# A change to a kernel

A Trainium2 kernel in raw Bass. Each change is traced through the code before it is run; then its result is given, and at the end why.

## The inputs

From the reference program:

~~~python
kernel_name = 'mk_seq_preln_d2_jaxref_r8_48e5ea'
~~~

The reference program's inputs, by name, type and shape:

~~~text
L0_attn_x: float32 [2, 1024, 256]
L0_attn_ln_q_g: float32 [256]
L0_attn_ln_q_b: float32 [256]
L0_attn_Wq: float32 [256, 256]
L0_attn_bq: float32 [256]
L0_attn_ln_kv_g: float32 [256]
L0_attn_ln_kv_b: float32 [256]
L0_attn_Wkv: float32 [256, 512]
L0_attn_bkv: float32 [512]
L0_attn_ln_h_g: float32 [16]
L0_attn_ln_h_b: float32 [16]
L0_attn_Wo: float32 [256, 256]
L0_attn_bo: float32 [256]
L0_ffn_w_router: float32 [64, 256]
L0_ffn_wg: float32 [64, 256, 176]
L0_ffn_wv: float32 [64, 256, 176]
L0_ffn_wo: float32 [64, 176, 256]
L0_ffn_swg: float32 [256, 176]
L0_ffn_swv: float32 [256, 176]
L0_ffn_swo: float32 [176, 256]
L1_attn_w_q_a: float32 [256, 192]
L1_attn_q_a_ln_w: float32 [192]
L1_attn_w_q_b: float32 [192, 3072]
L1_attn_w_kv_a: float32 [256, 128]
L1_attn_kv_a_ln_w: float32 [64]
L1_attn_w_kv_b: float32 [64, 4096]
L1_attn_w_o: float32 [2048, 256]
L1_ffn_W1: float32 [1024, 256]
L1_ffn_W2: float32 [256, 1024]
L1_ffn_W3: float32 [1024, 256]
~~~

## The kernel

This version passes the check below. Parts that the changes do not touch are left out, as marked.

~~~python
from contextlib import ExitStack
import numpy as np
import concourse.bass as bass
from concourse import mybir
ALU = mybir.AluOpType
ACT = mybir.ActivationFunctionType
AX = mybir.AxisListType
F32 = mybir.dt.float32
BF16 = mybir.dt.bfloat16
F32R = mybir.dt.float32r
U32 = mybir.dt.uint32
P = 128
B, S, D = 2, 1024, 256
T = B * S // P
TB = S // P
DK = D // P
# ... lines 17 to 24 left out
def reuse(eng, used, t, depth, per=1):
# ... lines 26 to 49 left out
class Mem:
    def __init__(self, nc, ctx, suffix=""):
        self.nc, self.ctx, self.suffix, self.sems = nc, ctx, suffix, []
    def sb(self, name, shape, dt=F32):
        return self.ctx.enter_context(self.nc.sbuf_tensor(name + self.suffix, shape, dt))
    def ps(self, name, shape, dt=F32):
        return self.ctx.enter_context(self.nc.psum_tensor(name + self.suffix, shape, dt))
    def sem(self, name):
        self.sems.append(self.nc.alloc_semaphore(name))
# ... lines 59 to 62 left out
def sems(m, prefix, names):
    return {n: m.sem(f"{prefix}_{n}") for n in names.split()}
# ... lines 65 to 109 left out
def three_passes(pe, out, terms):
    n = 0
    for a_head, a_rest, b_head, b_rest in terms:
        for a, b in ((a_head, b_head), (a_head, b_rest), (a_rest, b_head)):
            i = pe.matmul(out, a, b, start=n == 0, stop=n == 3 * len(terms) - 1)
            n += 1
    return i
# ... lines 117 to 242 left out
def l0_project(nc, m, c, x, mean_var, rstd, norm_var, slots, zero, cleared, w_qkv, bias_qkv, g_h, b_h, rot, qT, kT, v, duplicated):
    NH = 2 * H0
    with ExitStack() as ctx:
# ... lines 246 to 285 left out
        with nc.Block() as block:
# ... lines 287 to 379 left out
            def _(act):
# ... lines 381 to 411 left out
                def evacuate(b, t, u):
                    for i in range(4):
# ... lines 414 to 416 left out
                        act.activation(dst, turn_ps[0:ROWS0, i], ACT.Copy).then_inc(evacuated, 1)
# ... lines 418 to 494 left out
def l0_attend(nc, m, c, qT, kT, v, att, duplicated):
# ... lines 496 to 502 left out
    with ExitStack() as ctx:
# ... lines 504 to 540 left out
        with nc.Block() as block:
# ... lines 542 to 614 left out
            def _(dve):
# ... lines 616 to 618 left out
                def parts(g):
# ... lines 620 to 627 left out
                    dve.scalar_tensor_tensor(rest[:, :], row_max[:, :], -1.0, shift[:, 0, :], ALU.mult,
                                             ALU.subtract).then_inc(r_done, 1)
# ... lines 630 to 632 left out
                    dve.tensor_tensor(shift[:, 2, :], rest[:, :], shift[:, 1, :], ALU.subtract).then_inc(parts_done, 1)
# ... lines 634 to 660 left out
            def _(act):
# ... lines 662 to 667 left out
                def copy_shift(g):
# ... lines 669 to 671 left out
                    act.activation(shift_rows[0:QK0, :], t_bf[0:QK0, 0:P], ACT.Copy).then_inc(sh_copied, 1)
                def copy_out(g, qh):
                    act.wait_ge(pv_done, g * 16 + (FREE_W + 8 * qh + 8))
                    act.wait_ge(oT_done, g * 2 + (FREE_T + qh - 1))
                    act.activation(outT[:, qh, :], o_ps[:, :], ACT.Copy).then_inc(o_copied, 1)
# ... lines 677 to 710 left out
def l0_output(nc, m, c, a, att, x_dram, x):
    with ExitStack() as ctx:
# ... lines 713 to 715 left out
        y_ps = l.ps("y_ps", [P, 2, 512])
# ... lines 717 to 719 left out
        joined, turned, copied, y_done, added, w_loaded, x_loaded = (m.sem(f"l0o_{s}") for s in (
            "joined", "turned", "copied", "y_done", "added", "w_loaded", "x_loaded"))
        with nc.Block() as block:
            @block.sync
            def _(sp):
                sp.dma_start(w_o[:, :, :], a["L0_attn_Wo"].rearrange("(k p) n -> p k n", p=P)).then_inc(w_loaded, 16)
                sp.dma_start(bias_o[0:1, :], a["L0_attn_bo"][None, :]).then_inc(w_loaded, 16)
# ... lines 727 to 735 left out
            def _(pe):
                def turn(t):
                    reuse(pe, copied, t, 2)
                    pe.wait_ge(joined, t + 1)
                    for k in range(DK):
                        i = pe.transpose(turn_ps[:, t % 2, k * P:(k + 1) * P], att_now[:, t % 2, k * P:(k + 1) * P],
                                         c.ident[:, :])
                    i.then_inc(turned, 1)
                turn(0)
                pe.wait_ge(w_loaded, 32)
                for t in range(T):
# ... lines 747 to 752 left out
                    pe.matmul(y_ps[:, t % 2, 0:D], c.ones_row[0:1, :], bias_o[0:1, :], start=False, stop=True
                              ).then_inc(y_done, 1)
            @block.scalar
            def _(act):
                for t in range(T):
                    act.wait_ge(turned, t + 1)
                    reuse(act, y_done, t, 2)
                    act.activation(attT[:, t % 2], turn_ps[:, t % 2, 0:D].rearrange("p (k n) -> p k n", k=DK),
                                   ACT.Copy).then_inc(copied, 1)
            @block.vector
            def _(dve):
                dve.wait_ge(x_loaded, 16)
                for t in range(T):
                    dve.wait_ge(y_done, t + 1)
                    dve.tensor_tensor(x[:, t, :], x[:, t, :], y_ps[:, t % 2, 0:D], ALU.add).then_inc(added, 1)
# ... lines 768 to 798 left out
NE, TOPK, FE = 64, 6, 176
FE2 = FE - P
VC = 192
WC = VC + FE
SLOTS = 256
OVER0 = NE * SLOTS
NOVER = max(k + min(13 * k, (T * P * TOPK - 257 * k) // P) for k in range(1, T * P * TOPK // 257 + 1))
ROWS = OVER0 + NOVER * P
QUAD = 4
# ... lines 808 to 814 left out
def load_expert(eng, wgv, wo, sem, g, v, o):
    eng.dma_start(wgv[:, :, 0:FE], g.rearrange("(k p) n -> p k n", p=P)).then_inc(sem, 16)
    eng.dma_start(wgv[:, :, VC:WC], v.rearrange("(k p) n -> p k n", p=P)).then_inc(sem, 16)
    eng.dma_start(wo[:, 0, :], o[0:P, :]).then_inc(sem, 16)
    eng.dma_start(wo[0:FE2, 1, :], o[P:FE, :]).then_inc(sem, 16)
LOADS = 4 * 16
def expert_up(pe, wgv, xT, out):
    for j in range(3):
        w = min(P, WC - j * P)
        for k in range(DK):
            i = pe.matmul(out[j][0:w], wgv[:, k, j * P:j * P + w], xT[:, k, :], start=k == 0, stop=k == DK - 1)
    return i
def expert_gate(act, up, gate, sem):
    act.activation(gate[:, 0, :], up[0], ACT.Silu).then_inc(sem, 1)
    act.activation(gate[0:FE2, 1, :], up[1][0:FE2], ACT.Silu).then_inc(sem, 1)
# ... lines 830 to 833 left out
def expert_down(pe, hid, wo, out, t):
    pe.matmul(out, hid[:, 0, t * P:(t + 1) * P], wo[:, 0, :], start=True, stop=False)
    return pe.matmul(out, hid[:, 1, t * P:(t + 1) * P], wo[:, 1, :], start=False, stop=True)
def moe_route(nc, m, c, a, xn, xT, slot, weight, over_table):
    CH = 4
    NCH = T // CH
    with ExitStack() as ctx:
# ... lines 841 to 861 left out
        before = l.sb("before", [P, T + 1, NE])
# ... lines 863 to 874 left out
        x_ps = l.ps("xm_ps", [P, 4, 512])
        r_ps = l.ps("rt_ps", [P, 2, 512])
        n_ps = l.ps("nt_ps", [P, 2, 512])
        d = sems(m, "rt", "loaded made lower_made x_turned x_copied wr_turned wr_copied log_done log_copied top_done "
# ... lines 879 to 881 left out
        with nc.Block() as block:
# ... lines 883 to 900 left out
            def _(pe):
# ... lines 902 to 906 left out
                for ch in range(NCH):
                    for k in range(DK):
# ... lines 909 to 912 left out
                        i.then_inc(d["x_turned"], 1)
                pe.wait_ge(d["wr_copied"], 1)
                for ch in range(NCH):
                    pe.wait_ge(d["x_copied"], DK * (ch + 1))
# ... lines 917 to 935 left out
            def _(act):
# ... lines 937 to 939 left out
                for ch in range(NCH):
                    for k in range(DK):
                        act.wait_ge(d["x_turned"], DK * ch + k + 1)
                        act.activation(xT[:, k, ch * 512:(ch + 1) * 512], x_ps[:, (ch * DK + k) % 4, :], ACT.Copy
                                       ).then_inc(d["x_copied"], 1)
# ... lines 945 to 949 left out
            def _(dve):
                def over_e(ap):
                    return ap.unsqueeze(2).to_broadcast([P, T, NE])
                def over_t(ap):
                    return ap.unsqueeze(1).to_broadcast([P, T, NE])
                for ch in range(NCH):
                    dve.wait_ge(d["log_done"], ch + 1)
                    dve.tensor_copy(logits[:, ch * CH:(ch + 1) * CH, :],
                                    r_ps[:, ch % 2, 0:CH * NE].rearrange("p (t e) -> p t e", t=CH)
# ... lines 959 to 967 left out
                dve.tensor_tensor(shifted[:, :, :], logits[:, :, :], over_e(top[:, :, 0]), ALU.subtract
                                  ).then_inc(d["shift_done"], 1)
                dve.tensor_tensor(top_sh[:, :, :], top[:, :, 0:TOPK],
                                  top[:, :, 0:1].to_broadcast([P, T, TOPK]), ALU.subtract).then_inc(d["tsh_done"], 1)
# ... lines 972 to 991 left out
                for t in range(T):
# ... lines 993 to 995 left out
                    dve.tensor_tensor(before[:, t + 1, :], before[:, t, :], n_ps[:, t // 8, t % 8 * NE:(t % 8 + 1) * NE],
                                      ALU.add).then_inc(d["before_done"], 1)
                dve.wait_ge(d["before_done"], T)
                dve.tensor_scalar(extra[:, :], before[:, T, :], -float(SLOTS), None, ALU.add).then_inc(d["extra_done"], 1)
                dve.wait_ge(d["extra_done"], 1)
                dve.tensor_tensor(over_cmp[:, :, :], extra[:, :].unsqueeze(2).to_broadcast([P, NE, 16]),
                                  iota_k[:, :].unsqueeze(1).to_broadcast([P, NE, 16]), ALU.is_gt
# ... lines 1003 to 1009 left out
                dve.tensor_tensor(jump[:, :], ends[:, :], tiles[:, :], ALU.subtract).then_inc(d["jump_done"], 1)
                dve.wait_ge(d["jump_done"], 1)
                dve.tensor_scalar(jump[:, :], jump[:, :], float(P), float(OVER0 - SLOTS), ALU.mult, ALU.add
                                  ).then_inc(d["jump_done"], 1)
                dve.wait_ge(d["jump_done"], 2)
                dve.scalar_tensor_tensor(jump[:, :], iota_e[:, :], -float(SLOTS), jump[:, :], ALU.mult, ALU.add
# ... lines 1016 to 1020 left out
                dve.tensor_scalar(owner[:, :], owner[:, :], float(NE - 1), None, ALU.min).then_inc(d["owner_done"], 1)
                dve.wait_ge(d["rank_done"], 2)
                dve.tensor_tensor(rank[:, :, :], r_ps[:, :, :].rearrange("p h (t e) -> p (h t) e", e=NE),
                                  before[:, 0:T, :], ALU.add).then_inc(d["rank_read"], 1)
                dve.wait_ge(d["rank_read"], 1)
                dve.tensor_scalar(beyond[:, :, :], rank[:, :, :], float(SLOTS), None, ALU.is_ge
# ... lines 1027 to 1031 left out
                dve.scalar_tensor_tensor(place[:, :, :], over_t(iota_e[:, :]), float(SLOTS), rank[:, :, :], ALU.mult,
# ... lines 1033 to 1041 left out
                    dve.wait_ge(d["chosen_done"], j + 1)
                    dve.tensor_reduce(slot_f[:, :, j], chosen[:, j % 2], AX.X, ALU.add).then_inc(d["slotf_done"], 1)
                dve.wait_ge(d["slotf_done"], TOPK)
                dve.tensor_copy(slot[:, :, :], slot_f[:, :, :])
                dve.wait_ge(d["row_done"], 1)
                dve.tensor_copy(over_table[0:1, 0:NOVER], x_ps[0:1, 0, 0:NOVER])
                dve.tensor_copy(over_table[0:1, NOVER:NOVER + 1], ends[0:1, NE - 1:NE])
def moe_scatter(nc, m, c, a, x, xn, xT, slot, slots, cleared, prepare):
    CH = 4
    NCH = T // CH
    with nc.Block() as block, ExitStack() as ctx:
        scattered = m.sem("scattered")
        @block.gpsimd
        def _(pool):
            pool.wait_ge(cleared, 16 * 8)
            for t in range(T):
                for j in range(TOPK):
                    pool.indirect_dma_start(slots, bass.IndirectOffsetOnAxis(ap=slot[:, t, j:j + 1], axis=0),
                                            xn[:, t, :], None).then_inc(scattered, 16)
            pool.wait_ge(scattered, 16 * T * TOPK)
        prepare(block)
        meet(block, m, "prepared")
        l = Mem(nc, ctx)
        wgv = l.sb("sh_wgv", [P, DK, WC])
        wo = l.sb("sh_wo", [P, 2, D])
        gate = l.sb("sh_gate", [P, 2, 512])
        hid = l.sb("sh_hid", [P, 2, 512])
        up_ps = l.ps("shup_ps", [P, 2, 3, 512])
        y_ps = l.ps("shy_ps", [P, 2, 512])
        d = sems(m, "sh", "loaded padded rows_cleared up_done gate_done hid_done y_done y_added")
        @block.sync
        def _(sp):
            sp.wait_ge(d["rows_cleared"], 1)
            load_expert(sp, wgv, wo, d["loaded"], a["L0_ffn_swg"], a["L0_ffn_swv"], a["L0_ffn_swo"])
        @block.tensor
        def _(pe):
            pe.wait_ge(d["loaded"], LOADS)
            pe.wait_ge(d["padded"], 1)
            def up(ch):
                reuse(pe, d["hid_done"], ch, 2)
                expert_up(pe, wgv, xT[:, :, ch * 512:(ch + 1) * 512], [up_ps[:, ch % 2, j, :] for j in range(3)]
                          ).then_inc(d["up_done"], 1)
            up(0)
            for ch in range(NCH):
                if ch + 1 < NCH:
                    up(ch + 1)
                pe.wait_ge(d["hid_done"], ch + 1)
                for t in range(CH):
                    n = ch * CH + t
                    reuse(pe, d["y_added"], n, 2)
                    expert_down(pe, hid, wo, y_ps[:, n % 2, 0:D], t).then_inc(d["y_done"], 1)
        @block.scalar
        def _(act):
            for ch in range(NCH):
                act.wait_ge(d["up_done"], ch + 1)
                if ch:
                    act.wait_ge(d["hid_done"], ch)
                expert_gate(act, [up_ps[:, ch % 2, j, :] for j in range(3)], gate, d["gate_done"])
        @block.vector
        def _(dve):
            dve.memset(wo[:, 1, :], 0.0).then_inc(d["rows_cleared"], 1)
            dve.memset(wgv[:, :, FE:VC], 0.0)
            dve.memset(hid[:, 1, :], 0.0).then_inc(d["padded"], 1)
            for ch in range(NCH):
                dve.wait_ge(d["gate_done"], 2 * ch + 2)
                if ch:
                    dve.wait_ge(d["y_done"], ch * CH)
                if ch == 0:
                    dve.wait_ge(d["padded"], 1)
                expert_hidden(dve, [up_ps[:, ch % 2, j, :] for j in range(3)], gate, hid).then_inc(d["hid_done"], 1)
                for t in range(ch * CH, ch * CH + CH):
                    dve.wait_ge(d["y_done"], t + 1)
                    dve.tensor_tensor(x[:, t, :], x[:, t, :], y_ps[:, t % 2, 0:D], ALU.add).then_inc(d["y_added"], 1)
def load_over(eng, a, slots, over_table, i, rows, wgv, wo, sem):
    own = eng.value_load(over_table[0:1, bass.ds(i, 1)], min_val=0, max_val=NE - 1)
    region = slots[OVER0:ROWS, :].rearrange("(e p) d -> e p d", p=P)
    eng.dma_start(rows, region[bass.ds(i, 1)].rearrange("o p d -> (o p) d")).then_inc(sem, 16)
    load_expert(eng, wgv, wo, sem, *(a[f"L0_ffn_w{s}"][bass.ds(own, 1)].rearrange("o r n -> (o r) n") for s in "gvo"))
def moe_experts(nc, m, c, a, slots, wgv, wo, bufs, over_table, over_rows, over_first, over_loaded):
    NG4 = NE // QUAD
# ... lines 1122 to 1130 stand in the diff
        y_ps = l.ps("ex_y_ps", [P, 2, D])
# ... lines 1132 to 1142 stand in the diff
            quad(NG4 - 1)
        def is_last(g):
# ... lines 1145 to 1150 stand in the diff
                def load(e, b):
                    sp.dma_start(rows[:, b], region[bass.ds(e, 1)].rearrange("o p t d -> p (o t) d")
# ... lines 1153 to 1196 stand in the diff
                                             c.ident[:, :])
# ... lines 1198 to 1237 stand in the diff
                        e = g * QUAD + b
                        act.wait_ge(d["up_done"], e + 1)
# ... lines 1240 to 1248 stand in the diff
                def copy_in(g, b):
                    e = g * QUAD + b
# ... lines 1251 to 1272 stand in the diff
    with ExitStack() as ctx:
        l = Mem(nc, ctx)
        xT = l.sb("orowsT", [P, QUAD, DK, P])
        gate = l.sb("ov_gate", [P, QUAD, 2, P])
        hid = l.sb("ov_hid", [P, QUAD, 2, P])
        out = l.sb("ov_out", [P, QUAD, D])
        up_ps = l.ps("ov_up_ps", [P, QUAD, 512])
        x_ps = l.ps("ov_x_ps", [P, QUAD, DK, P])
        y_ps = l.ps("ov_y_ps", [P, QUAD, D])
        d = sems(m, "ov", "hid_cleared x_turned x_copied up_done gate_done hid_done y_done y_copied stored out_free")
        region = slots[OVER0:ROWS, :].rearrange("(e p) d -> e p d", p=P)
        ROUND = LOADS + 16
        def up(b):
            return [up_ps[:, b, j * P:(j + 1) * P] for j in range(3)]
        def rounds(eng, quad):
            tiles = eng.value_load(over_table[0:1, NOVER:NOVER + 1], min_val=0, max_val=NOVER)
            with eng.Fori(0, NOVER // QUAD // 2) as pair:
                for q in range(2):
                    n = pair * 2 + q
                    with eng.If(n * QUAD < tiles):
                        quad(pair, n, q)
        with nc.Block() as block:
            @block.sync
            def _(sp):
                for u in range(QUAD, 2 * QUAD):
                    sp.sem_inc(loaded[u], ROUND)
                tiles = sp.value_load(over_table[0:1, NOVER:NOVER + 1], min_val=0, max_val=NOVER)
                with sp.Fori(1, NOVER // QUAD // 2) as pair:
                    for q in range(2):
                        n = pair * 2 + q
                        with sp.If(n * QUAD < tiles):
                            for b in range(QUAD):
                                u = (1 - q) * QUAD + b
                                sp.wait_ge(d["y_done"], n * QUAD + (FREE_Y - 2 * QUAD + b + 1))
                                load_over(sp, a, slots, over_table, n * QUAD + b, rows[:, u], wgv[:, u], wo[:, u],
                                          loaded[u])
                for u in range(2 * QUAD):
                    sp.wait_ge(loaded[u], ROUND)
            @block.tensor
            def _(pe):
                def quad(pair, n, q):
                    for b in range(QUAD):
                        u = (1 - q) * QUAD + b
                        pe.wait_ge(loaded[u], pair * ROUND + ROUND)
                        if b % 2 == 0:
                            pe.wait_ge(d["x_copied"], n * 2 + (b // 2 + 1))
                        for k in range(DK):
                            i = pe.transpose(x_ps[:, b, k, :], rows[:, u, k * P:(k + 1) * P], c.ident[:, :])
                        i.then_inc(d["x_turned"], 1)
                    for b in range(QUAD):
                        u = (1 - q) * QUAD + b
                        if b % 2 == 0:
                            pe.wait_ge(d["x_copied"], n * 2 + (b // 2 + 3))
                        pe.wait_ge(d["hid_done"], n * QUAD + (b + 1))
                        expert_up(pe, wgv[:, u], xT[:, b], up(b)).then_inc(d["up_done"], 1)
                    for b in range(QUAD):
                        u = (1 - q) * QUAD + b
                        pe.wait_ge(d["hid_done"], n * QUAD + (b + 1 + QUAD))
                        if b % 2 == 0:
                            pe.wait_ge(d["y_copied"], n * 2 + (b // 2 + 1))
                        expert_down(pe, hid[:, b], wo[:, u], y_ps[:, b, :], 0).then_inc(d["y_done"], 1)
                pe.sem_inc(d["y_done"], FREE_Y)
                pe.sem_inc(d["up_done"], QUAD)
                pe.wait_ge(first, QUAD * ROUND)
                rounds(pe, quad)
            @block.scalar
            def _(act):
                def quad(pair, n, q):
                    for b in range(QUAD):
                        act.wait_ge(d["up_done"], n * QUAD + (b + 1 + QUAD))
                        act.wait_ge(d["hid_done"], n * QUAD + (b + 1))
                        expert_gate(act, up(b), gate[:, b], d["gate_done"])
                    for h in range(2):
                        act.wait_ge(d["y_done"], n * QUAD + (2 * h + 2 + FREE_Y))
                        act.wait_ge(d["out_free"], n * 2 + (h + 1))
                        act.activation(out[:, 2 * h:2 * h + 2, :], y_ps[:, 2 * h:2 * h + 2, :], ACT.Copy
                                       ).then_inc(d["y_copied"], 1)
                act.sem_inc(d["y_copied"], 2)
                rounds(act, quad)
            @block.vector
            def _(dve):
                def quad(pair, n, q):
                    for h in range(2):
                        dve.wait_ge(d["x_turned"], n * QUAD + (2 * h + 2))
                        dve.wait_ge(d["up_done"], n * QUAD + (2 * h + 2))
                        dve.tensor_copy(xT[:, 2 * h:2 * h + 2], x_ps[:, 2 * h:2 * h + 2]).then_inc(d["x_copied"], 1)
                    for b in range(QUAD):
                        dve.wait_ge(d["gate_done"], n * (2 * QUAD) + (2 * b + 2))
                        dve.wait_ge(d["y_done"], n * QUAD + (b + 1 + FREE_Y - QUAD))
                        expert_hidden(dve, up(b), gate[:, b], hid[:, b]).then_inc(d["hid_done"], 1)
                dve.memset(hid[:, :, 1, :], 0.0).then_inc(d["hid_cleared"], 1)
                dve.wait_ge(d["hid_cleared"], 1)
                dve.sem_inc(d["x_copied"], 2)
                dve.sem_inc(d["hid_done"], QUAD)
                rounds(dve, quad)
            @block.gpsimd
            def _(pool):
                def quad(pair, n, q):
                    for h in range(2):
                        pool.wait_ge(d["y_copied"], n * 2 + (h + 3))
                        pool.dma_start(region[bass.ds(n * QUAD + 2 * h, 2)].rearrange("o p d -> p o d"),
                                       out[:, 2 * h:2 * h + 2, :]).then_inc(d["stored"], 16)
                    pool.wait_ge(d["stored"], n * 32 + 32)
                    pool.sem_inc(d["out_free"], 2)
                pool.sem_inc(d["out_free"], 2)
                rounds(pool, quad)
def layer0_moe(nc, m, c, a, work, x, slot, weight, slots, cleared, prepare):
    with ExitStack() as ctx:
        l = Mem(nc, ctx)
        over_table = l.sb("over_table", [1, NOVER + 1], mybir.dt.int32)
        with ExitStack() as ctx2:
            l2 = Mem(nc, ctx2)
            xT = l2.sb("xT_moe", [P, DK, T * P])
# ... lines 1386 to 1391 left out
            moe_route(nc, m, c, a, work, xT, slot, weight, over_table)
            moe_scatter(nc, m, c, a, x, work, xT, slot, slots, cleared, prepare)
        with ExitStack() as ctx2:
            l2 = Mem(nc, ctx2)
            wgv = l2.sb("ex_wgv", [P, 2 * QUAD, DK, WC])
            wo = l2.sb("ex_wo", [P, 2 * QUAD, 2, D])
            over_rows = l2.sb("orows", [P, 2 * QUAD, D])
            over_first = m.sem("ov_first")
            over_loaded = [m.sem(f"ov_loaded{b}") for b in range(2 * QUAD)]
            moe_experts(nc, m, c, a, slots, wgv, wo, 2 * QUAD, over_table, over_rows, over_first, over_loaded)
            moe_overflow(nc, m, c, a, slots, wgv, wo, over_table, over_rows, over_first, over_loaded)
# ... lines 1403 to 1408 left out
def l1_weights(block, nc, m, c, a, w_a, w_q, w_o, kv_gain, rope):
    with ExitStack() as ctx:
# ... lines 1411 to 1419 left out
        d = sems(m, "w1", "loaded turn_done copied abs_done abs_read out_done out_read")
# ... lines 1421 to 1439 left out
        def _(pe):
            def turn(h):
                u = h % 2
                reuse(pe, d["copied"], h, 2)
                for k in range(2):
                    pe.transpose(turn_ps[:, u, k * QC:(k + 1) * QC], q_b[:, k, h, 0:DN], c.ident[0:QC, 0:QC])
                pe.transpose(turn_ps[:, u, QLR:QLR + R], kv_b[:, h, 0:DN], c.ident[0:R, 0:R])
                pe.transpose(turn_ps[:, u, QLR + R:QLR + 2 * R], kv_b[:, h, DN:DN + DV], c.ident[0:R, 0:R]
                             ).then_inc(d["turn_done"], 1)
# ... lines 1449 to 1485 left out
def l1_project(nc, m, c, d, b, x, mean_var, rstd, w_a, w_q, kv_gain, rope, qT, kT, lat_head, lat_rest, shiftT, late=None):
    n0 = TB * b
    if late is not None:
        slot, weight, slots, got = late
        RING = got.shape[1]
    FREE_T, FREE_Q = 2, 4
    with ExitStack() as ctx:
# ... lines 1493 to 1510 left out
        x_ps = l.ps("x1_ps", [P, 512])
# ... lines 1512 to 1518 left out
        def before(eng, used, t, per=1):
            if not isinstance(t, int) or t + n0 > 0:
                eng.wait_ge(used, (t + n0) * per)
        with nc.Block() as block:
# ... lines 1523 to 1587 left out
            def _(dve):
                def normalise(t):
                    before(dve, d["xT_done"], t)
                    dve.tensor_scalar(xh[:, :], x[:, t + n0, :], mean_var[:, t + n0, 0:1], rstd[:, bass.ds(t + n0, 1)],
                                      ALU.subtract, ALU.mult).then_inc(d["xh_done"], 1)
# ... lines 1593 to 1698 left out
            def _(act):
# ... lines 1700 to 1718 left out
                def turned_a(t):
# ... lines 1720 to 1724 left out
                    act.activation(kT[:, bass.ds(t * P, P)], at_ps[:, 2 * P:3 * P], ACT.Copy).then_inc(d["at_copied"], 1)
# ... lines 1726 to 1792 left out
def l1_attend(nc, m, c, d, b, qT, kT, lat_head, lat_rest, oT, w, parted, staged, scale, sums_dram, shiftT, later=None):
    LAG = 3
    ROWS = [(qt, k0, min(512, (qt + 1) * P - k0)) for qt in range(TB) for k0 in range(0, (qt + 1) * P, 512)]
# ... lines 1796 to 1805 left out
    if later is not None:
        x, slot, weight, slots, got = later
    with ExitStack() as ctx:
# ... lines 1809 to 1822 left out
        with nc.Block() as block:
            @block.sync
            def _(sp):
# ... lines 1826 to 1838 left out
                def spread(pair):
                    n = pair + p0
                    stored = n * 16 + 16
# ... lines 1842 to 1844 left out
                    sp.wait_ge(d["inv_stored"], stored)
# ... lines 1846 to 2096 left out
def l1_output(block, d, b, oT, w_o, x, y_ps, tiles=range(TB), taken=None):
# ... lines 2098 to 2120 left out
def layer1_attention(nc, m, c, a, work, x, w_a, w_q, w_o, kv_gain, rope, oT, scale, spare, late=None):
    sums_dram = nc.dram_tensor("l1_inverse", [2, 2, 2, 512], F32, kind="Internal").ap()
    if late is not None:
        rows = oT[:, :, :].rearrange("p h n -> p (h n)")[:, 0:5 * TOPK * D].rearrange("p (r j n) -> p r j n", r=5,
                                                                                       j=TOPK)
        slot, weight, slots = late
# ... lines 2127 to 2133 left out
    with ExitStack() as ctx:
# ... lines 2135 to 2143 left out
        for b in range(B):
# ... lines 2145 to 2148 left out
            if b < B - 1:
                with ExitStack() as ctx2, nc.psum_tensor("y1_ps_0", [P, 2, 512], F32) as y_ps, nc.Block() as block:
# ... lines 2151 to 2230 left out
def layer1_ffn(nc, m, c, a, x, mean_var, rstd, w_up, w_down, y_dram, stored):
    CH = 512 // P
    NCH = T // CH
    with ExitStack() as ctx:
# ... lines 2235 to 2245 left out
        x_head = l.sb("x_head", [P, DK, CH * P], F32R)
        x_rest = l.sb("x_rest", [P, DK, CH * P], F32R)
        act_out = l.sb("silu_out", [P, 2, 512])
        hid = l.sb("hid", [P, 4, 512])
        hid_head = l.sb("hid_head", [P, FK, 512], F32R)
        hid_rest = l.sb("hid_rest", [P, FK, 512], F32R)
        x_ps = l.ps("x4_ps", [P, 2, 512])
        g_ps = l.ps("g4_ps", [P, 2, 512])
        u_ps = l.ps("u4_ps", [P, 2, 512])
        y_ps = l.ps("y4_ps", [P, 2, 512])
        d = sems(m, "ff", "xh_done x_turned x_copied x_rest_done hid_head_done hid_rest_done g_done u_done silu_done hid_done y_done y_added started")
        with nc.Block() as block:
# ... lines 2258 to 2264 left out
            def _(pe):
                def turn(ch):
                    for k in range(DK):
                        for t in range(CH):
                            if k == 0:
                                pe.wait_ge(d["xh_done"], ch * CH + (t + 1))
                            if t == 0 and not (isinstance(ch, int) and ch == 0):
                                pe.wait_ge(d["x_rest_done"], ch * DK - (DK - 1 - k))
                            i = pe.transpose(x_ps[:, k, t * P:(t + 1) * P], xh[:, t, k * P:(k + 1) * P], c.ident[:, :])
                        i.then_inc(d["x_turned"], 1)
                def up(ch):
                    pe.wait_ge(d["x_rest_done"], ch * DK + DK)
                    for f in range(FK):
                        n = ch * FK + f
                        if not (isinstance(ch, int) and ch == 0 and f < 2):
                            pe.wait_ge(d["silu_done"], n - 1)
                        i = three_passes(pe, g_ps[:, f % 2, :], [
                            (up_head[:, 0, k, f * P:(f + 1) * P], up_rest[:, 0, k, f * P:(f + 1) * P],
                             x_head[:, k, :], x_rest[:, k, :]) for k in range(DK)])
                        i.then_inc(d["g_done"], 1)
                        if not (isinstance(ch, int) and ch == 0 and f < 2):
                            pe.wait_ge(d["hid_done"], n - 1)
                        i = three_passes(pe, u_ps[:, f % 2, :], [
                            (up_head[:, 1, k, f * P:(f + 1) * P], up_rest[:, 1, k, f * P:(f + 1) * P],
                             x_head[:, k, :], x_rest[:, k, :]) for k in range(DK)])
                        i.then_inc(d["u_done"], 1)
                def down(ch):
                    pe.wait_ge(d["hid_rest_done"], ch * FK + FK)
                    for t in range(CH):
                        if not (isinstance(ch, int) and ch == 0 and t < 2):
                            pe.wait_ge(d["y_added"], ch * CH + (t - 1))
                        i = three_passes(pe, y_ps[:, t % 2, 0:D], [
                            (hid_head[:, f, t * P:(t + 1) * P], hid_rest[:, f, t * P:(t + 1) * P],
                             down_head[:, f, :], down_rest[:, f, :]) for f in range(FK)])
                        i.then_inc(d["y_done"], 1)
# ... lines 2300 to 2388 left out
def transformer(nc, a, out):
    with ExitStack() as ctx:
# ... lines 2391 to 2403 left out
        slots = nc.dram_tensor("slots", [ROWS, D], F32, kind="Internal").ap()
# ... lines 2405 to 2418 left out
        with ExitStack() as ctx2:
# ... lines 2420 to 2425 left out
            with ExitStack() as ctx3, nc.psum_tensor("y1_ps_1", [P, 2, 512], F32) as y_ps, nc.Block() as block:
# ... lines 2427 to 2432 left out
        stored = m.sem("stored")
# ... lines 2434 to 2470 left out
~~~

## The check

Each version is built for the chip and then run in the instruction-level simulator with its race detector on. The run must end, and the outputs must be finite and agree with the reference within bounds. A version can fail by a data race, a semaphore race, a deadlock, NaN or inf, wrong values, a read of memory that it has not written, or a refusal by the build. The simulator fills memory that was never written with NaN and refuses most reads of bytes that still belong to an earlier tile.

## Change 1, to the kernel above

~~~diff
--- before.py
+++ after.py
@@ -1122,9 +1122,12 @@
     with ExitStack() as ctx:
         l = Mem(nc, ctx)
         rows = l.sb("rows", [P, QUAD, 2, D])
-        xT = l.sb("rowsT", [P, 2, DK, SLOTS])
+        x_head, x_rest = l.sb("rowsT_head", [P, 2, DK, SLOTS], F32R), l.sb("rowsT_rest", [P, 2, DK, SLOTS], F32R)
+        gv_head, gv_rest = l.sb("gv_head", [P, 2, DK, WC], F32R), l.sb("gv_rest", [P, 2, DK, WC], F32R)
+        o_head, o_rest = l.sb("o_head", [P, QUAD, 2, D], F32R), l.sb("o_rest", [P, QUAD, 2, D], F32R)
         gate = l.sb("ex_gate", [P, 2, 2, SLOTS])
         hid = l.sb("ex_hid", [P, 2, 2, SLOTS])
+        h_head, h_rest = l.sb("ex_hid_head", [P, QUAD, 2, SLOTS], F32R), l.sb("ex_hid_rest", [P, QUAD, 2, SLOTS], F32R)
         out = l.sb("ex_out", [P, 2, 2, D])
         up_ps = l.ps("ex_up_ps", [P, 2, 3, 512])
         x_ps = l.ps("ex_x_ps", [P, DK, SLOTS])
@@ -1132,11 +1135,12 @@
         w_loaded = [m.sem(f"ex_w_loaded{b}") for b in range(QUAD)]
         r_loaded = [m.sem(f"ex_r_loaded{b}") for b in range(QUAD)]
         stored = [m.sem(f"ex_stored{b}") for b in range(2)]
-        d = sems(m, "ex", "padded rows_cleared x_turned x_copied up_done gate_done hid_done y_done y_copied")
+        d = sems(m, "ex", "padded rows_cleared x_turned x_headed x_rested gv_headed gv_rested o_headed o_rested up_done "
+                 "gate_done hid_done h_headed h_rested y_done y_copied")
         region = slots[0:OVER0, :].rearrange("(e t p) d -> e p t d", p=P, t=2)
         def up(u):
             return [up_ps[:, u, j, 0:SLOTS] for j in range(3)]
-        def rounds(eng, quad, first=0):
+        def rounds(eng, quad):
             quad(0)
             with eng.Fori(1, NG4 - 1) as g:
                 quad(g)
@@ -1145,6 +1149,8 @@
             return isinstance(g, int) and g == NG4 - 1
         def is_first(g):
             return isinstance(g, int) and g == 0
+        def exists(g, b):
+            return not (is_last(g) and b >= QUAD) and not (is_first(g) and b < 0)
         with nc.Block() as block:
             @block.sync
             def _(sp):
@@ -1153,44 +1159,74 @@
                                  ).then_inc(r_loaded[b], 16)
                     load_expert(sp, wgv[:, b], wo[:, b], w_loaded[b],
                                 *(a[f"L0_ffn_w{n}"][bass.ds(e, 1)].rearrange("o r n -> (o r) n") for n in "gvo"))
+                def store(g, b):
+                    e = g * QUAD + b
+                    sp.wait_ge(d["y_copied"], e + 1)
+                    sp.dma_start(region[bass.ds(e, 1)].rearrange("o p t d -> p (o t) d"), out[:, b % 2]
+                                 ).then_inc(stored[b % 2], 16)
                 def quad(g):
                     for b in range(QUAD):
                         e = g * QUAD + b
-                        sp.wait_ge(d["y_copied"], e + 1)
-                        sp.dma_start(region[bass.ds(e, 1)].rearrange("o p t d -> p (o t) d"), out[:, b % 2]
-                                     ).then_inc(stored[b % 2], 16)
+                        sp.wait_ge(d["x_turned"], e + 1)
+                        sp.wait_ge(d["gv_rested"], e + 1)
+                        sp.wait_ge(d["o_rested"], e + 1)
                         if not is_last(g):
                             load(e + QUAD, b)
                         else:
                             over(QUAD + b, b)
+                        if exists(g, b - 2):
+                            store(g, b - 2)
                 def over(i, u):
                     load_over(sp, a, slots, over_table, i, over_rows[:, u], wgv[:, u], wo[:, u], over_loaded[u])
                 sp.wait_ge(d["rows_cleared"], 1)
                 for b in range(QUAD):
                     load(b, b)
-                quad(0)
-                with sp.Fori(1, NG4 - 1) as g:
-                    quad(g)
-                quad(NG4 - 1)
+                rounds(sp, quad)
+                store(NG4, -2)
+                store(NG4, -1)
                 for b in range(2):
                     sp.wait_ge(stored[b], 16 * NE // 2)
             @block.gpsimd
             def _(pool):
-                pool.wait_ge(d["rows_cleared"], 1)
-                pool.wait_ge(d["y_copied"], NE // 2)
-                for b in range(QUAD):
-                    u = QUAD + b
-                    load_over(pool, a, slots, over_table, b, over_rows[:, u], wgv[:, u], wo[:, u], over_first)
+                def rest_up(g, b):
+                    e = g * QUAD + b
+                    pool.wait_ge(d["gv_headed"], e + 1)
+                    pool.tensor_tensor(gv_rest[:, b % 2].rearrange("p k n -> p (k n)"),
+                                       wgv[:, b % QUAD].rearrange("p k n -> p (k n)"),
+                                       gv_head[:, b % 2].rearrange("p k n -> p (k n)"), ALU.subtract
+                                       ).then_inc(d["gv_rested"], 1)
+                def rest_down(g, b):
+                    e = g * QUAD + b
+                    pool.wait_ge(d["o_headed"], e + 1)
+                    pool.tensor_tensor(o_rest[:, b % QUAD].rearrange("p k n -> p (k n)"),
+                                       wo[:, b % QUAD].rearrange("p k n -> p (k n)"),
+                                       o_head[:, b % QUAD].rearrange("p k n -> p (k n)"), ALU.subtract
+                                       ).then_inc(d["o_rested"], 1)
+                def quad(g):
+                    for b in range(QUAD):
+                        if exists(g, b + 2):
+                            rest_up(g, b + 2)
+                        if exists(g, b + 1):
+                            rest_down(g, b + 1)
+                rest_up(0, 0)
+                rest_up(0, 1)
+                rest_down(0, 0)
+                quad(0)
+                with pool.Fori(1, NG4 // 2) as g:
+                    quad(g)
+                for i in range(QUAD):
+                    quad(NG4 // 2 + i)
+                    load_over(pool, a, slots, over_table, i, over_rows[:, QUAD + i], wgv[:, QUAD + i], wo[:, QUAD + i], over_first)
+                with pool.Fori(NG4 // 2 + QUAD, NG4 - 1) as g:
+                    quad(g)
+                quad(NG4 - 1)
             @block.tensor
             def _(pe):
                 def turn(g, b):
                     e = g * QUAD + b
-                    if b < QUAD:
-                        pe.wait_ge(r_loaded[b], g * 16 + 16)
-                    else:
-                        pe.wait_ge(r_loaded[0], g * 16 + 32)
+                    pe.wait_ge(r_loaded[b % QUAD], g * 16 + 16 * (b // QUAD + 1))
                     if not (is_first(g) and b == 0):
-                        pe.wait_ge(d["x_copied"], e)
+                        pe.wait_ge(d["x_rested"], e)
                     for k in range(DK):
                         for t in range(2):
                             i = pe.transpose(x_ps[:, k, t * P:(t + 1) * P], rows[:, b % QUAD, t, k * P:(k + 1) * P],
@@ -1198,40 +1234,70 @@
                     i.then_inc(d["x_turned"], 1)
                 def project(g, b):
                     e = g * QUAD + b
-                    pe.wait_ge(w_loaded[b], g * LOADS + LOADS)
-                    pe.wait_ge(d["x_copied"], e + 1)
+                    pe.wait_ge(d["gv_rested"], e + 1)
+                    pe.wait_ge(d["x_rested"], e + 1)
                     if not (is_first(g) and b < 2):
                         pe.wait_ge(d["hid_done"], e - 1)
-                    expert_up(pe, wgv[:, b], xT[:, b % 2], up(b % 2)).then_inc(d["up_done"], 1)
+                    u = b % 2
+                    for j in range(3):
+                        cols = slice(j * P, min(WC, j * P + P))
+                        i = three_passes(pe, up(u)[j][0:cols.stop - cols.start],
+                                         [(gv_head[:, u, k, cols], gv_rest[:, u, k, cols], x_head[:, u, k, :], x_rest[:, u, k, :])
+                                          for k in range(DK)])
+                    i.then_inc(d["up_done"], 1)
                 def down(g, b):
                     e = g * QUAD + b
-                    pe.wait_ge(d["hid_done"], e + 1)
+                    u = b % QUAD
+                    pe.wait_ge(d["h_rested"], e + 1)
+                    pe.wait_ge(d["o_rested"], e + 1)
                     if not (is_first(g) and b == 0):
                         pe.wait_ge(d["y_copied"], e)
                     for t in range(2):
-                        i = expert_down(pe, hid[:, b % 2], wo[:, b % QUAD], y_ps[:, t, :], t)
+                        tokens = slice(t * P, t * P + P)
+                        i = three_passes(pe, y_ps[:, t, :], [(h_head[:, u, k, tokens], h_rest[:, u, k, tokens], o_head[:, u, k, :],
+                                                             o_rest[:, u, k, :]) for k in range(2)])
                     i.then_inc(d["y_done"], 1)
                 def quad(g):
                     for b in range(QUAD):
                         project(g, b)
-                        if not (is_last(g) and b == QUAD - 1):
-                            turn(g, b + 1)
-                        if not (is_first(g) and b == 0):
-                            down(g, b - 1)
+                        if exists(g, b + 2):
+                            turn(g, b + 2)
+                        if exists(g, b - 2):
+                            down(g, b - 2)
                 pe.wait_ge(d["padded"], 1)
                 turn(0, 0)
+                turn(0, 1)
                 rounds(pe, quad)
+                down(NG4, -2)
                 down(NG4, -1)
             @block.scalar
             def _(act):
+                def head_up(g, b):
+                    e = g * QUAD + b
+                    act.wait_ge(w_loaded[b % QUAD], g * LOADS + LOADS * (b // QUAD + 1))
+                    if not (is_first(g) and b < 2):
+                        act.wait_ge(d["up_done"], e - 1)
+                    act.activation(gv_head[:, b % 2].rearrange("p k n -> p (k n)"),
+                                   wgv[:, b % QUAD].rearrange("p k n -> p (k n)"), ACT.Copy).then_inc(d["gv_headed"], 1)
+                def head_down(g, b):
+                    e = g * QUAD + b
+                    act.wait_ge(w_loaded[b % QUAD], g * LOADS + LOADS * (b // QUAD + 1))
+                    if not (is_first(g) and b < QUAD):
+                        act.wait_ge(d["y_done"], e - QUAD + 1)
+                    act.activation(o_head[:, b % QUAD], wo[:, b % QUAD], ACT.Copy).then_inc(d["o_headed"], 1)
+                def head_hidden(g, b):
+                    e = g * QUAD + b
+                    act.wait_ge(d["hid_done"], e + 1)
+                    if not is_first(g):
+                        act.wait_ge(d["y_done"], e - QUAD + 1)
+                    act.activation(h_head[:, b], hid[:, b % 2], ACT.Copy).then_inc(d["h_headed"], 1)
                 def copy_out(g, b):
                     e = g * QUAD + b
                     act.wait_ge(d["y_done"], e + 1)
-                    if not (is_first(g) and b < 2):
-                        if b >= 0:
-                            act.wait_ge(stored[b % 2], g * 32 + b // 2 * 16)
-                        else:
-                            act.wait_ge(stored[1], g * 32 - 16)
+                    if b < 0:
+                        act.wait_ge(stored[b % 2], g * 32 - 16)
+                    elif not is_first(g):
+                        act.wait_ge(stored[b % 2], g * 32)
                     act.activation(out[:, b % 2], y_ps[:, :, :], ACT.Copy).then_inc(d["y_copied"], 1)
                 def quad(g):
                     for b in range(QUAD):
@@ -1240,9 +1306,19 @@
                         if not (is_first(g) and b < 2):
                             act.wait_ge(d["hid_done"], e - 1)
                         expert_gate(act, up(b % 2), gate[:, b % 2], d["gate_done"])
-                        if not (is_first(g) and b == 0):
-                            copy_out(g, b - 1)
+                        if exists(g, b + 2):
+                            head_up(g, b + 2)
+                        if exists(g, b + 1):
+                            head_down(g, b + 1)
+                        head_hidden(g, b)
+                        if exists(g, b - 2):
+                            copy_out(g, b - 2)
+                act.wait_ge(d["padded"], 1)
+                head_up(0, 0)
+                head_up(0, 1)
+                head_down(0, 0)
                 rounds(act, quad)
+                copy_out(NG4, -2)
                 copy_out(NG4, -1)
             @block.vector
             def _(dve):
@@ -1251,22 +1327,31 @@
                     dve.wait_ge(d["x_turned"], e + 1)
                     if not (is_first(g) and b < 2):
                         dve.wait_ge(d["up_done"], e - 1)
-                    dve.tensor_copy(xT[:, b % 2], x_ps[:, :, :]).then_inc(d["x_copied"], 1)
+                    dve.tensor_copy(x_head[:, b % 2], x_ps[:, :, :]).then_inc(d["x_headed"], 1)
+                    dve.wait_ge(d["x_headed"], e + 1)
+                    dve.tensor_tensor(x_rest[:, b % 2], x_ps[:, :, :], x_head[:, b % 2], ALU.subtract
+                                      ).then_inc(d["x_rested"], 1)
                 def quad(g):
                     for b in range(QUAD):
                         e = g * QUAD + b
-                        if not (is_last(g) and b == QUAD - 1):
-                            copy_in(g, b + 1)
                         dve.wait_ge(d["gate_done"], e * 2 + 2)
                         if not (is_first(g) and b < 2):
-                            dve.wait_ge(d["y_done"], e - 1)
+                            dve.wait_ge(d["h_headed"], e - 1)
+                            dve.wait_ge(d["h_rested"], e - 1)
                         expert_hidden(dve, up(b % 2), gate[:, b % 2], hid[:, b % 2]).then_inc(d["hid_done"], 1)
+                        if exists(g, b + 2):
+                            copy_in(g, b + 2)
+                        dve.wait_ge(d["h_headed"], e + 1)
+                        if not is_first(g):
+                            dve.wait_ge(d["y_done"], e - QUAD + 1)
+                        dve.tensor_tensor(h_rest[:, b], hid[:, b % 2], h_head[:, b], ALU.subtract).then_inc(d["h_rested"], 1)
                 dve.memset(wo[:, :, 1, :], 0.0).then_inc(d["rows_cleared"], 1)
                 for b in range(bufs):
                     dve.memset(wgv[:, b, :, FE:VC], 0.0)
                 dve.memset(hid[:, :, 1, :], 0.0).then_inc(d["padded"], 1)
                 dve.wait_ge(d["padded"], 1)
                 copy_in(0, 0)
+                copy_in(0, 1)
                 rounds(dve, quad)
 def moe_overflow(nc, m, c, a, slots, wgv, wo, over_table, rows, first, loaded):
     FREE_Y = QUAD + 1
~~~

### Trace

1. Hunks in order.
 - Tiles: `xT` becomes `x_head`/`x_rest` (F32R, two slots). `gv_head`/`gv_rest` have two slots; `o_head`/`o_rest` and `h_head`/`h_rest` have QUAD slots.
 - Semaphores: `x_copied` goes; `x_headed x_rested gv_headed gv_rested o_headed o_rested h_headed h_rested` come. `rounds` loses `first`; `exists` is new.
 - SP: `store` is split out and delayed by two experts; loads are gated on `x_turned`, `gv_rested`, `o_rested`.
 - Pool: `rest_up`, `rest_down`, and `load_over` moved between quads.
 - PE: `turn` two ahead, `project` and `down` in three passes, `down` two behind.
 - ACT: `head_up`, `head_down`, `head_hidden`; `copy_out` two behind.
 - DVE: `copy_in` writes head and rest; `h_rest` is added.

2. Space. The additions are 4096 (x) + 11776 (gv: 2·2·368·4 twice) + 16384 (o) + 16384 (h) = 48640 bytes per partition. The printed tiles of this phase come to 23552 (`wgv`) + 16384 (`wo`) + 8192 (`orows`) + 8192 (`rows`) + 4·4096 (`x`, `gate`, `hid`, `out`) + 48640 = 121344 bytes. The outer residents (`x`, `work`, layer-1 weights) are allocated in lines left out, so the total cannot be formed; this stays as residual risk. PSUM is unchanged: `up_ps` 6 banks, `x_ps` 1, `y_ps` 1, all 8. Seven more semaphores net, against the 256 on the core, of which some are reserved; the full count also needs unseen lines.

3. Operand legality. Pool touches `wgv`, `wo`, `gv_*`, `o_*`, all in SBUF, so its ban on PSUM is not met. DVE `x_ps - x_head` has one PSUM input. Writes to PSUM come only from PE. In `project`, j=2 gives `cols` 256..368, M=112, N=256; out is `up(u)[2][0:112]`, matching as before. In `down`, M=128 and N=256. Shapes of `h_head[:, b]` and `hid[:, b % 2]` are both [P,2,256]. The F32R operands of each matmul are written as F32R by ACT, DVE or Pool. `three_passes` is already used on F32R pairs in `layer1_ffn`. Closed as far as the text shows.

4. Accumulation. `y_ps` t=0 and t=1 share one bank. Each starts with start=True, which clears the bank's bits; does t=1 damage t=0? The t=0 group has issued all six matmuls before t=1 starts, and the clear changes bits, not data. In `project` each j has its own bank. Closed.

5. First reads of padding. `head_up` reads all of `wgv[:, b]`, including FE:VC; `head_down` reads `wo` rows 48..127 of plane 1. The memsets come before `padded`, and ACT does `act.wait_ge(d["padded"], 1)`. SP waits `rows_cleared` before loading, so w_loaded carries the `wo` memset too. Pool lost its own `rows_cleared` wait: are its `load_over` writes to `wo[:, 4..7]` ordered after the memset? Pool has passed `gv_headed`, ACT before that waited w_loaded, and SP before that waited `rows_cleared`. Closed by that chain.

6. Weight slot reuse. SP at expert e issues `load(e+4)` into slot b after `x_turned`, `gv_rested`, `o_rested` ≥ e+1. These are PE's read of `rows`, Pool's reads of `wgv`/`wo`, and, through `gv_headed`/`o_headed`, ACT's reads. No matmul now reads `wgv` or `wo`. In the last quad `over(QUAD+b, b)` has the same gate. Since both rests for e follow w_loaded's full count, two loads never share `w_loaded[b]` in flight; the same holds for `r_loaded`, by `x_turned`.

7. Counts. `head_up(0,4)` waits `w_loaded[0]` ≥ 0+64·2 = 128, the second load. `turn(0,4)` waits `r_loaded[0]` ≥ 32. Middle g=7, b=5: slot 1, 7·64+128 = 576 = nine loads; expert 33 is the ninth in slot 1. Correct.

8. Reuse of the split tiles.
 - `gv_head` slot e%2: `up_done` ≥ e−1 means project(e−2) finished. Pool's rewrite of `gv_rest` follows `gv_headed` and so inherits it.
 - `x_head`: `copy_in` waits the same `up_done` ≥ e−1. `x_ps`: PE waits `x_rested` ≥ e, after both DVE reads.
 - `o_head` slot e%4: `y_done` ≥ e−3 means down(e−4). For b=4, g=0 the guard `b < QUAD` is false, so it waits 1: right. `o_rest` inherits it.
 - `h_head`/`h_rest`: `y_done` ≥ e−3 on both ACT and DVE.
 - `hid` slot e%2: DVE waits `h_headed` and `h_rested` ≥ e−1. The old `y_done` wait disappears, but PE no longer reads `hid`. `gate` still waits `hid_done` ≥ e−1.

9. DVE same-engine reads. `x_rest` reads `x_head` after `dve.wait_ge(d["x_headed"], e + 1)`. `h_rest` reads `hid` after `h_headed` ≥ e+1, which ACT raises only past `hid_done` ≥ e+1. Both carry a completion wait, as the Trainium skill's VectorE page asks for same-engine read-after-write.

10. Deadlock, first trips. ACT makes gv 0, gv 1, o 0; Pool follows; PE turns 0, DVE copies 0, PE turns 1, DVE copies 1. PE project(0), then turn(2) needs `x_rested` ≥ 2: present. ACT iteration 0: gates, head_up(2) needs `up_done` ≥ 1, head_down(1), head_hidden(0) needs `hid_done` 1. DVE has hidden(0) before copy_in(2), so no circle. PE turn(3) needs `x_rested` 3, from DVE iteration 0. PE iteration 2: turn(4) needs load(4), gated on expert 0 only; down(0) needs `h_rested` 1 and `o_rested` 1. ACT iteration 2 ends in copy_out(0).

11. Middle and last. At iteration e ACT's head_down(e+1) needs `y_done` ≥ e−2, i.e. down(e−3), in PE iteration e−1, which needs copy_out(e−4), ACT iteration e−2. SP's store(e−2) waits copy_out(e−2) at ACT iteration e; head_up(e+2) there needs load(e+2), issued at SP iteration e−2 before store(e−4). No circle. At the tail, PE down(62) and down(63), ACT copy_out(62) and copy_out(63), SP store(62) and store(63): the six calls with NG4 match.

12. `copy_out` thresholds. b=−2 at g: expert 4g−2 has 2g−1 earlier even stores, 32g−16; b=0 has 2g, 32g; g=0 none. At NG4, 496 = 31 stores. SP ends with 16·32 = 512 on each. Stores of one parity are ordered by the next copy's wait, so no semaphore overlap.

13. Pool coverage. Quad 0, Fori 1..7, quads 8..11 with one `load_over` each, Fori 12..14, quad 15: each g once. Counts: rest_up 2 + 60 + 2 = 64; rest_down 1 + 63 = 64. `over_first` still gets 4·(4·16+16) = 320 = QUAD·ROUND. The dropped `y_copied ≥ NE//2` guarded nothing in slots 4..7: no expert uses them, and they are first read in `moe_overflow`.

14. Values. head·head + head·rest + rest·head omits only rest·rest. Each pair splits the same source and the contraction slices match (k for `project`, plane k for `down`). No wrong index shows.

15. Weighing. No printed line yields a race, hang or wrong value. The riskiest new access is Pool's read of `wgv`/`wo` against SP's reload, closed by `sp.wait_ge(d["gv_rested"], e + 1)` and `sp.wait_ge(d["o_rested"], e + 1)`. The remaining doubt is 47.5 KiB more SBUF and seven semaphores against unseen residents, which would show as a build refusal. The forecast is a pass.

Verdict before the run: it passes the check (chance of passing: 77 in 100).

### Result

The version passed the check. It also gave the right result on a Trainium2 chip.

## Why change 1 passed

A near version deadlocked:

~~~text
DeadlockException: Deadlock detected!
simulate(): machine quiescent with 9 timeline(s) still parked — deadlock:
  Core 0: ACT waits for SP, SP waits for ACT.
  The program has branches, so an instruction said to be still to come may never run.
  Core 0: ACT is stuck at I-7959 (EventSemaphore, just before kernel.py:1271): ex_w_loaded0 (Sem185) is 64 and must be >= 128. SP I-6899 (DMACopy, kernel.py:816) would add 16, but comes 2 instructions after I-6897, where SP is stuck; 7 more instructions would add to it.
[cut]
~~~

From that version to this one:

~~~diff
--- before.py
+++ after.py
@@ -1160,14 +1160,21 @@
                     load_expert(sp, wgv[:, b], wo[:, b], w_loaded[b],
                                 *(a[f"L0_ffn_w{n}"][bass.ds(e, 1)].rearrange("o r n -> (o r) n") for n in "gvo"))
+                def store(g, b):
+                    e = g * QUAD + b
+                    sp.wait_ge(d["y_copied"], e + 1)
+                    sp.dma_start(region[bass.ds(e, 1)].rearrange("o p t d -> p (o t) d"), out[:, b % 2]
+                                 ).then_inc(stored[b % 2], 16)
                 def quad(g):
                     for b in range(QUAD):
                         e = g * QUAD + b
-                        sp.wait_ge(d["y_copied"], e + 1)
-                        sp.dma_start(region[bass.ds(e, 1)].rearrange("o p t d -> p (o t) d"), out[:, b % 2]
-                                     ).then_inc(stored[b % 2], 16)
+                        sp.wait_ge(d["x_turned"], e + 1)
+                        sp.wait_ge(d["gv_rested"], e + 1)
+                        sp.wait_ge(d["o_rested"], e + 1)
                         if not is_last(g):
                             load(e + QUAD, b)
                         else:
                             over(QUAD + b, b)
+                        if exists(g, b - 2):
+                            store(g, b - 2)
                 def over(i, u):
                     load_over(sp, a, slots, over_table, i, over_rows[:, u], wgv[:, u], wo[:, u], over_loaded[u])
@@ -1176,4 +1183,6 @@
                     load(b, b)
                 rounds(sp, quad)
+                store(NG4, -2)
+                store(NG4, -1)
                 for b in range(2):
                     sp.wait_ge(stored[b], 16 * NE // 2)
~~~

The order could most easily have broken between SP's reload of a weight slot and ACT's output copy. ACT's iteration for expert 2 runs `head_up(g, b + 2)`, which for expert 4 waits on `w_loaded[0]` for 0 + 64·2 = 128. Only afterwards does the same iteration reach `copy_out(g, b - 2)`, the first increment of `y_copied`.

The near version put `sp.wait_ge(d["y_copied"], e + 1)` before `load(e + QUAD, b)`. SP therefore needed `y_copied` ≥ 1 before loading expert 4, while ACT needed that load before giving `y_copied`. The message fits: `ex_w_loaded0` is 64, must be ≥ 128, and ACT and SP wait for each other. It does not print SP's wait, but it puts SP two instructions before the first weight load of expert 4, and the near version's only wait there is the one on `y_copied`. Its line 1271, which is line 1280 in this version because the SP edits add nine lines, is the activation in `head_up`, so the ACT call is `head_up(0, 4)`.

Here the load waits only on the slot's readers: `x_turned`, `gv_rested` and `o_rested` ≥ e + 1. For expert 0 these come from the prologues, without any `copy_out`. `store(g, b - 2)` follows the load, so SP's wait for `copy_out(0)` comes after loads 4, 5 and 6 are issued. The rule comes from the code's program order and is confirmed by the message.

The trace in hindsight. The forecast was right. Steps 10 and 11 decided it: turn(4) "needs load(4), gated on expert 0 only", and load(e+2) is "issued at SP iteration e−2 before store(e−4)". Step 6 supplies the safety side, that all readers of the slot are covered by the three waits.

The 48640 added bytes, the threshold 576, the 496 and 512 store counts and the 64 rests each way recount correctly.

Steps 2 and 15 left the space and semaphore totals open because they depend on left-out lines; the build accepting the kernel settles both. Step 3's operand legality closed only "as far as the text shows"; the build and the chip run settle it too.

To carry over. When a pipeline's output copy is moved later than the next weight-slot read on the same engine, check that the reload waits only on that slot's readers, not on the output copy.
